# A change to a kernel

A Trainium2 kernel in Tile. Each change is traced through the code before it is run; then its result is given, and at the end why.

## The inputs

From the reference program:

~~~python
kernel_name = 'mk_adj_preln_d2_adj_512_771476'
def setup_inputs(seed: int = 0):
    np.random.seed(seed)
    _w = jnp.asarray
    def _rec_inputs():
        import jax
        import jax.numpy as jnp
        _gk = jax.random.key(seed)
        x = -0.0003929 + 0.9999 * jax.random.normal(jax.random.fold_in(_gk, 1), (64, 256, 512), jnp.float32)
        _a = jax.random.bernoulli(jax.random.fold_in(_gk, 2), 0.015625, (64, 256, 256))
        _a = jnp.logical_or(_a, jnp.eye(256, dtype=bool))
        _af = _a.astype(jnp.float32)
        _af = _af * jax.random.uniform(jax.random.fold_in(_gk, 3), (64, 256, 256), jnp.float32, 0.05, 1)
        adj = _af
        return x, adj
    x, adj = _rec_inputs()
    def _L0_gnn_setup():
        import jax, jax.numpy as jnp
        import numpy as np
        EPS = 1e-06
        key = jax.random.key(seed)
        k1, k2, k3 = jax.random.split(key, 3)
        B, N, F, O = (8, 4096, 512, 512)
        x = jax.random.normal(k1, (B, N, F), dtype=jnp.float32)
        adj = jax.random.uniform(k2, (B, N, N), dtype=jnp.float32)
        W = jax.random.normal(k3, (O, 2 * F), dtype=jnp.float32) * (1.0 / np.sqrt(2 * F))
        return {'x': x, 'adj': adj, 'W': W}
    _L0_gnn_all = _L0_gnn_setup()
    _L0_gnn_in = {k: v for k, v in _L0_gnn_all.items() if k in ('W', )}
    del _L0_gnn_all
    def _L1_gnn_setup():
        import jax, jax.numpy as jnp
        import numpy as np
        B, N, DIN, DOUT, K = (4, 2048, 512, 512, 3)
        key = jax.random.key(seed)
        ks = jax.random.split(key, 8)
        X = jax.random.normal(ks[0], (B, N, DIN), dtype=jnp.float32)
        A = jax.random.uniform(ks[1], (B, N, N), dtype=jnp.float32)
        Wv = jax.random.normal(ks[2], (DIN, DOUT), dtype=jnp.float32) * 0.02
        bv = jax.random.normal(ks[3], (DOUT,), dtype=jnp.float32) * 0.02
        aw = jax.random.normal(ks[4], (2 * DOUT, 1), dtype=jnp.float32) * 0.05
        ab = jax.random.normal(ks[5], (1,), dtype=jnp.float32) * 0.05
        Wk = jax.random.normal(ks[6], (K, DIN, DOUT), dtype=jnp.float32) * 0.02
        bk = jax.random.normal(ks[7], (K, DOUT), dtype=jnp.float32) * 0.02
        return {'X': X, 'A': A, 'Wv': Wv, 'bv': bv, 'aw': aw, 'ab': ab, 'Wk': Wk, 'bk': bk}
    _L1_gnn_all = _L1_gnn_setup()
    _L1_gnn_in = {k: v for k, v in _L1_gnn_all.items() if k in ('Wv', 'bv', 'aw', 'ab', 'Wk', 'bk', )}
    del _L1_gnn_all
    return {
        "x": x,
        "adj": adj,
        "L0_gnn_W": _L0_gnn_in["W"],
        "L1_gnn_Wv": _L1_gnn_in["Wv"],
        "L1_gnn_bv": _L1_gnn_in["bv"],
        "L1_gnn_aw": _L1_gnn_in["aw"],
        "L1_gnn_ab": _L1_gnn_in["ab"],
        "L1_gnn_Wk": _L1_gnn_in["Wk"],
        "L1_gnn_bk": _L1_gnn_in["bk"],
    }
~~~

## The kernel

This version passes the check below.

~~~python
from contextlib import ExitStack
import concourse.bass as bass
import concourse.tile as tile
from concourse import mybir
from concourse.masks import make_identity
from concourse._compat import with_exitstack
FP = mybir.dt.float32
BF = mybir.dt.bfloat16
AF = mybir.ActivationFunctionType
ALU = mybir.AluOpType
AX = mybir.AxisListType
P = 128
Q = 32
LN_EPS = 1e-5
DEG_EPS = 1e-6
SUM_EPS = 1e-12
SLOPE = 0.2
def bcast(ap, offset, n):
    return bass.AP(tensor=ap.tensor, offset=ap.offset + offset, ap=[[0, P], [1, n]])
@with_exitstack
def gnn_two_layers(ctx: ExitStack, tc: tile.TileContext, x, adj, w0, wv, bv, aw, ab, wk, bk, out):
    nc = tc.nc
    G, N, F = x.shape
    NC, FC, NW = N // P, F // P, wk.shape[0]
    assert N == NC * P and F == FC * P == 512 and NC == 2 and NW == 3
    half = F // 2
    HW = half + 2
    const = ctx.enter_context(tc.tile_pool(name="const", bufs=1))
    loads = ctx.enter_context(tc.tile_pool(name="loads", bufs=3))
    early = ctx.enter_context(tc.tile_pool(name="early", bufs=2))
    small = ctx.enter_context(tc.tile_pool(name="small", bufs=4))
    dram = ctx.enter_context(tc.tile_pool(name="dram", bufs=2, space=bass.MemoryType.DRAM))
    X, A = {}, {}
    def load(g, what):
        if what is X:
            X[g] = loads.tile([P, NC, F], FP, name="x")
            nc.sync.dma_start(X[g], x[g].rearrange("(c p) f -> p c f", p=P))
        else:
            A[g] = loads.tile([P, NC, N], FP, name="a", bufs=4)
            nc.sync.dma_start(A[g], adj[g].rearrange("(c p) j -> p c j", p=P))
    names = ("b11", "b21", "b22", "t1", "t2", "t3", "t4")
    def forms(name, width):
        return {k: const.tile([P, FC // 2, width], FP, name=f"{name}_{k}") for k in names}
    B0, B1, B2 = forms("l0", F), forms("l1", F), forms("l1s", HW)
    bk_sb = const.tile([P, F], FP, name="bk_sb")
    c0 = const.tile([P, 1], FP, name="c0")
    ident = const.tile([P, P], FP, name="ident")
    mhalf = const.tile([P, NC], FP, name="mhalf")
    zero = const.tile([P, F], BF, name="zero")
    def combine(b, b12):
        nc.vector.tensor_sub(b["t1"], b12, b["b11"])
        yield
        nc.vector.tensor_sub(b["t2"], b["b22"], b["t1"])
        yield
        nc.vector.tensor_sub(b["t3"], b["b22"], b12)
        yield
        nc.vector.tensor_sub(b["t4"], b["b21"], b["t2"])
        yield
    def weights_l0(w0_sb, sp, spp):
        b12 = sp.tile([P, FC // 2, F], FP, name="l0_b12")
        for oc in range(FC):
            for side in range(2):
                pt = spp.tile([P, FC, P], FP, name="tr")
                for k in range(FC):
                    kc = side * FC + k
                    nc.tensor.transpose(pt[:, k, :], w0_sb[oc][:, kc * P : (kc + 1) * P], ident)
                put = nc.scalar.copy if side else nc.vector.tensor_copy
                for kh, to in enumerate((b12, B0["b22"]) if side else (B0["b11"], B0["b21"])):
                    put(to[:, :, oc * P : (oc + 1) * P], pt[:, 2 * kh : 2 * kh + 2, :])
        for _ in combine(B0, b12):
            pass
    def flipped_on_pe(src, width, pool, spp, name):
        t = pool.tile([P, width // P, P, NC], FP, name=name, bufs=1)
        for c in range(NC):
            pt = spp.tile([P, FC, P], FP, name="tr")
            for k in range(width // P):
                nc.tensor.transpose(pt[:, k, :], src[:, c, k * P : (k + 1) * P], ident)
            (nc.scalar.copy if c else nc.vector.tensor_copy)(t[:, :, :, c], pt[:, : width // P, :])
        return t
    def weights_l1():
        aw_sb, *wv_sb, b12 = (work.tile([P, 2, F], FP, name=n, bufs=3 if n == "x1" else 1) for n in ("x1", "u", "o", "q1"))
        b12s = work.tile([P, NC, 2, HW], FP, name="e", bufs=2).rearrange("p c s w -> p (c s) w")[:, : FC // 2, :]
        scr, bv_sb = (work.tile([P, F], FP, name=n) for n in ("z0", "z1"))
        biases = [work.tile([P, F], FP, name=n) for n in ("m16_1", "m167_1", "tt")]
        vc = small.tile([P, 2, FC], FP, name="vc", bufs=1)
        cc = small.tile([P, 2], FP, name="cc", bufs=1)
        ab_sb = small.tile([P, 1], FP, name="ab_sb", bufs=1)
        src = [wk[k].rearrange("(h c p) o -> h p c o", p=P, h=2) for k in range(NW)]
        nc.sync.dma_start(aw_sb.rearrange("p s f -> p (s f)"), bcast(aw, 0, 2 * F))
        for h in range(2):
            nc.sync.dma_start(wv_sb[h], wv.rearrange("(h c p) o -> h p c o", p=P, h=2)[h])
        yield
        halves = ((b12s, 0, 1), (B2["b22"], 1, 1), (B2["b11"], 0, 0), (B2["b21"], 1, 0))
        for to, kh, col in halves:
            nc.sync.dma_start(to[:, :, :half], src[0][kh][:, :, col * half : (col + 1) * half])
            nc.gpsimd.memset(to[:, :, half + 1], 0.0)
        yield
        for to, k, kh in ((b12, 2, 0), (B1["b22"], 2, 1), (B1["b11"], 1, 0), (B1["b21"], 1, 1)):
            nc.sync.dma_start(to, src[k][kh])
        yield
        for c in range(FC):
            for s in range(2):
                nc.vector.scalar_tensor_tensor(scr, wv_sb[c // 2][:, c % 2, :], 1.0, aw_sb[:, s, :], op0=ALU.mult,
                                               op1=ALU.mult, accum_out=vc[:, s, c : c + 1])
            yield
        for to, kh, col in halves:
            nc.vector.tensor_copy(to[:, :, half], vc[:, col, 2 * kh : 2 * kh + 2])
        yield
        yield from combine(B2, b12s)
        nc.sync.dma_start(bv_sb, bcast(bv, 0, F))
        nc.sync.dma_start(ab_sb, bcast(ab, 0, 1))
        for k in range(NW):
            nc.sync.dma_start(biases[k], bcast(bk, k * F, F))
        yield
        for s in range(2):
            nc.vector.scalar_tensor_tensor(scr, bv_sb, 1.0, aw_sb[:, s, :], op0=ALU.mult, op1=ALU.mult,
                                           accum_out=cc[:, s : s + 1])
        nc.vector.scalar_tensor_tensor(c0, cc[:, 0:1], cc[:, 1:2], ab_sb, op0=ALU.add, op1=ALU.add)
        yield
        yield from combine(B1, b12)
        nc.vector.tensor_add(bk_sb, biases[0], biases[1])
        nc.vector.tensor_add(bk_sb, bk_sb, biases[2])
        yield
    def norm_relu(src, to):
        stats = small.tile([P, NC, 6], FP, name="stats")
        mv = small.tile([P, NC, 2], FP, name="mv")
        for c in range(NC):
            nc.vector.bn_stats(stats[:, c, :], src[:, c, :])
            nc.vector.bn_aggr(mv[:, c, :], stats[:, c, :])
            if c == 0:
                yield
        ve = small.tile([P, NC], FP, name="ve")
        nc.gpsimd.tensor_scalar(ve, mv[:, :, 1], LN_EPS, None, op0=ALU.add)
        rstd = small.tile([P, NC], FP, name="rstd")
        nc.gpsimd.tensor_tensor(rstd, ve, mhalf, op=ALU.pow)
        yield
        nmr = small.tile([P, NC], FP, name="nmr")
        nc.vector.scalar_tensor_tensor(nmr, mv[:, :, 0], -1.0, rstd, op0=ALU.mult, op1=ALU.mult)
        for c in range(NC):
            nc.scalar.activation(to[:, c, :], src[:, c, :], AF.Relu, bias=nmr[:, c : c + 1],
                                 scale=rstd[:, c : c + 1])
            yield
    class Flip:
        def __init__(self, width, name):
            self.width, self.name = width, name
            self.turned = early.tile([P, width // Q, Q, NC], FP, name=f"turned{width}", bufs=2 if width == N else 1)
            self.d = dram.tile([width, P // Q, Q * NC], FP, name="d" + name)
        def turn(self, src, c=slice(None)):
            nc.vector.transpose(self.turned.rearrange("p b r c -> p c b r")[:, c],
                                src.rearrange("p c (b s) -> p c b s", s=Q)[:, c])
        def put(self):
            for q in range(P // Q):
                nc.sync.dma_start(self.d[:, q, :].rearrange("(b s) m -> s b m", s=Q),
                                  self.turned[q * Q : (q + 1) * Q].rearrange("p b r c -> p b (r c)"))
        def get(self, pool, bufs=1):
            t = pool.tile([P, self.width // P, P, NC], FP, name=self.name, bufs=bufs)
            nc.sync.dma_start(t.rearrange("p k n c -> p k (n c)"),
                              self.d.rearrange("(k p) q m -> p k (q m)", p=P))
            return t
    def blocks(ht, pool, name, bufs=1):
        a11, a12, a21, a22 = (ht[:, 2 * k : 2 * k + 2, :, c] for c in range(2) for k in range(2))
        s1, s2, s3, s4 = (pool.tile([P, 2, P], FP, name=f"{name}_s{i}", bufs=bufs) for i in range(1, 5))
        nc.gpsimd.tensor_add(s1, a21, a22)
        nc.gpsimd.tensor_sub(s2, s1, a11)
        nc.gpsimd.tensor_sub(s3, a11, a21)
        nc.gpsimd.tensor_sub(s4, a12, s2)
        return a11, a12, a22, s1, s2, s3, s4
    def matmul(ps, lhs, rhs, start, stop):
        nc.tensor.matmul(ps, lhs, rhs, start=start, stop=stop, skip_group_check=True)
    def seven(a, b, banks, width, name, c12, c22, c11=None, c21=None):
        a11, a12, a22, s1, s2, s3, s4 = a
        p, r, d = (bank[:, :width] for bank in banks)
        def add(ps, lhs, rhs, start=False):
            for k in range(FC // 2):
                matmul(ps, lhs[:, k, :], rhs[:, k, :], start and k == 0, k == FC // 2 - 1)
        add(p, a11, b["b11"], True)
        nc.scalar.copy(r, p)
        yield
        add(p, s2, b["t2"])
        nc.scalar.copy(d, p)
        m16 = work.tile([P, width], FP, name=f"m16_{name}")
        nc.scalar.copy(m16, p)
        yield
        add(r, a12, b["b21"])
        if c11 is not None:
            nc.scalar.copy(c11, r)
        yield
        add(d, s3, b["t3"])
        m167 = work.tile([P, width], FP, name=f"m167_{name}")
        nc.scalar.copy(m167, d)
        yield
        add(p, s1, b["t1"], True)
        nc.vector.tensor_add(c22, p, m167)
        yield
        add(d, a22, b["t4"])
        if c21 is not None:
            nc.scalar.copy(c21, d)
        yield
        add(p, s4, b["b22"])
        nc.vector.tensor_add(c12, p, m16)
        yield
    def spread(accs, lt, rhs):
        for k in reversed(range(NC)):
            for c in range(NC):
                matmul(accs[c], lt[:, k, :, c], rhs[:, k, :], False, k == 0)
            yield
    H0T, ANT, X1, H1T, E, TT, Q1, SJI = ({} for _ in range(8))
    def scaled(a):
        deg = small.tile([P, NC], FP, name="deg")
        nc.vector.tensor_reduce(deg, a, AX.X, ALU.add)
        rdeg = small.tile([P, NC], FP, name="rdeg")
        nc.vector.tensor_scalar_max(deg, deg, DEG_EPS)
        nc.vector.reciprocal(rdeg, deg)
        an = early.tile([P, NC, N], FP, name="an", bufs=2)
        for c in range(NC):
            nc.scalar.mul(an[:, c, :], a[:, c, :], rdeg[:, c : c + 1])
        return an
    def prepare(g):
        h = early.tile([P, NC, F], FP, name="h", bufs=1)
        yield from norm_relu(X[g], h)
        flip = Flip(F, "h0t")
        flip.turn(h, 0)
        yield
        flip.turn(h, 1)
        flip.put()
        yield
        an = scaled(A[g])
        yield
        flip_a = Flip(N, "ant")
        flip_a.turn(an)
        flip_a.put()
        yield
        ht = flip.get(early)
        yield
        H0T[g] = blocks(ht, early, "h0t")
        yield
        ANT[g] = flip_a.get(early)
        yield
    def layer0(g):
        q = work.tile([P, NC, F], FP, name="q0")
        yield from seven(H0T.pop(g), B0, banks0, F, "0", q[:, 0, :], q[:, 1, :])
        steps = spread(banks0[1:], ANT.pop(g), q)
        next(steps)
        yield
        next(steps)
        x, x1 = X.pop(g), work.tile([P, NC, F], FP, name="x1", bufs=3)
        for c in range(NC):
            nc.vector.scalar_tensor_tensor(x1[:, c, :], banks0[1 + c], 0.0, x[:, c, :], op0=ALU.max, op1=ALU.add)
        X1[g] = x1
        yield
    def turn1(g):
        h = early.tile([P, NC, F], FP, name="h", bufs=1)
        yield from norm_relu(X1[g], h)
        flip = Flip(F, "h1t")
        flip.turn(h, 0)
        yield
        flip.turn(h, 1)
        flip.put()
        yield
        ht = flip.get(work, 2)
        yield
        H1T[g] = blocks(ht, work, "h1t", 2)
        yield
    def own(g):
        e = E[g] = work.tile([P, NC, 2, HW], FP, name="e", bufs=2)
        yield from seven(H1T[g], B2, [banks0[0]] + banks2, HW, "s", e[:, 0, 1, :], e[:, 1, 1, :],
                         e[:, 0, 0, :], e[:, 1, 0, :])
        sj = small.tile([P, NC], FP, name="sj")
        nc.vector.tensor_copy(sj, e[:, :, 0, half])
        si = small.tile([P, 2, NC], FP, name="si")
        nc.vector.tensor_scalar(si[:, 0, :], e[:, :, 1, half], c0, None, op0=ALU.add)
        nc.vector.tensor_scalar(si[:, 1, :], si[:, 0, :], SLOPE, None, op0=ALU.mult)
        SJI[g] = sj, si
        yield
    def transition(g):
        sj, si = SJI.pop(g)
        d = dram.tile([P, NC], FP, name="ds")
        nc.sync.dma_start(d, sj)
        yield
        row = work.tile([P, P, NC], FP, name="row")
        nc.sync.dma_start(row.rearrange("p n c -> p (n c)"),
                          d.rearrange("p c -> (p c)").rearrange("(o n) -> o n", o=1).to_broadcast([P, N]))
        yield
        z = [work.tile([P, NC, N], FP, name=f"z{i}") for i in range(2)]
        for i, scale in enumerate((1.0, SLOPE)):
            for c in range(NC):
                nc.scalar.activation(z[i][:, c, :].rearrange("p (c n) -> p c n", c=NC),
                                     row.rearrange("p n c -> p c n"), AF.Exp, bias=si[:, i, c : c + 1], scale=scale)
            yield
        nc.vector.tensor_max(z[0], z[0], z[1])
        yield
        tot = small.tile([P, NC], FP, name="tot")
        for c in range(NC):
            nc.vector.scalar_tensor_tensor(z[1][:, c, :], z[0][:, c, :], 1.0, A[g][:, c, :], op0=ALU.mult,
                                           op1=ALU.mult, accum_out=tot[:, c : c + 1])
        del A[g]
        yield
        rtot = small.tile([P, NC], FP, name="rtot")
        nc.vector.tensor_scalar(tot, tot, SUM_EPS, None, op0=ALU.add)
        nc.vector.reciprocal(rtot, tot)
        t = early.tile([P, NC, N], FP, name="an", bufs=2)
        for c in range(NC):
            nc.scalar.mul(t[:, c, :], z[1][:, c, :], rtot[:, c : c + 1])
        yield
        flip = Flip(N, "tt")
        flip.turn(t)
        flip.put()
        yield
        TT[g] = flip.get(work)
        yield
    def pair(g):
        q = Q1[g] = work.tile([P, NC, F], FP, name="q1")
        yield from seven(H1T.pop(g), B1, banks1, F, "1", q[:, 0, :], q[:, 1, :])
    def twice(g):
        e, tt, x1, q = E.pop(g), TT.pop(g), X1.pop(g), Q1.pop(g)
        def seed(c):
            nc.vector.tensor_add(banks1[c].rearrange("p (s f) -> p s f", s=2), e[:, c, :, :half],
                                 bk_sb.rearrange("p (s f) -> p s f", s=2))
        u = work.tile([P, NC, F], FP, name="u")
        steps = spread(banks1[1:], tt, q)
        seed(0)
        next(steps)
        yield
        next(steps)
        for c in range(NC):
            nc.scalar.copy(u[:, c, :], banks1[1 + c])
        yield
        seed(1)
        yield
        o = work.tile([P, NC, F], FP, name="o")
        for c in range(NC):
            for k in range(NC):
                matmul(banks1[c], tt[:, k, :, c], u[:, k, :], False, k == NC - 1)
            nc.vector.scalar_tensor_tensor(o[:, c, :], banks1[c], 0.0, x1[:, c, :], op0=ALU.max, op1=ALU.add)
            yield
        nc.sync.dma_start(out[g].rearrange("(c p) f -> p c f", p=P), o)
        yield
    def loads_of(g):
        for what in (X, A):
            load(g, what)
            yield
    def first(sp, spp):
        load(0, X)
        w0_sb = [sp.tile([P, 2 * F], FP, name=f"w0_sb{oc}") for oc in range(FC)]
        for oc in range(FC):
            nc.sync.dma_start(w0_sb[oc], w0[oc * P : (oc + 1) * P, :])
        load(0, A)
        for what in (X, A):
            load(1, what)
        make_identity(nc, ident)
        nc.gpsimd.memset(mhalf, -0.5)
        nc.gpsimd.memset(zero, 0.0)
        h = early.tile([P, NC, F], FP, name="h", bufs=1)
        for _ in norm_relu(X[0], h):
            pass
        H0T[0] = blocks(flipped_on_pe(h, F, early, spp, "h0t"), early, "h0t")
        weights_l0(w0_sb, sp, spp)
        ANT[0] = flipped_on_pe(scaled(A[0]), N, early, spp, "ant")
    TURN = ("EWU NL NEU mUIWL NL NNU NEL EWNU EUL ENL ENL EWP WNL L IO MP MO MP WO MP EMO NMP WO WP O WO MOP")
    LAST = "mEU UE UO UO U UO P O EEP O EEP O EEP OOO eP E eP P u ue ueu eu uep ep ep ep ep p p V V V V V V"
    def run(order, pieces):
        for step in order.replace(" ", ""):
            next(pieces.get(step, iter(())), None)
    with tc.manual_schedule(engines={getattr(mybir.EngineType, e) for e in ("PE", "DVE", "Activation", "Pool", "SP")}):
        with tc.tile_pool(name="setup", bufs=1) as sp, \
                tc.tile_pool(name="setup_ps", bufs=3, space=bass.MemoryType.PSUM) as spp:
            first(sp, spp)
        work = ctx.enter_context(tc.tile_pool(name="work", bufs=1))
        psum = ctx.enter_context(tc.tile_pool(name="psum", bufs=1, space=bass.MemoryType.PSUM))
        banks0 = [psum.tile([P, F], FP, name=f"bank0_{i}") for i in range(3)]
        banks1 = [psum.tile([P, F], FP, name=f"bank1_{i}") for i in range(3)]
        banks2 = [psum.tile([P, F], FP, name=f"bank2_{i}") for i in range(2)]
        for bank in banks0[1:] + banks1[1:] + banks2:
            nc.tensor.matmul(bank, zero[:, :P], zero, start=True, stop=True)
        norms, w = {}, weights_l1()
        for g in range(G):
            norms[g] = turn1(g)
            run(TURN, {"I": loads_of(g + 2) if g + 2 < G else iter(()), "N": prepare(g + 1) if g + 1 < G else iter(()),
                       "L": layer0(g), "M": norms[g], "W": w,
                       **({"m": norms.pop(g - 1), "O": own(g - 1)} if g > 0 else {}),
                       **({"E": transition(g - 2), "P": pair(g - 2)} if g > 1 else {}),
                       **({"U": twice(g - 3)} if g > 2 else {})})
        run(LAST, {"m": norms.pop(G - 1), "U": twice(G - 3), "E": transition(G - 2), "P": pair(G - 2),
                   "O": own(G - 1), "u": twice(G - 2), "e": transition(G - 1), "p": pair(G - 1), "V": twice(G - 1)})
_INS = ["x", "adj", "L0_gnn_W", "L1_gnn_Wv", "L1_gnn_bv", "L1_gnn_aw", "L1_gnn_ab", "L1_gnn_Wk", "L1_gnn_bk"]
_OUTS = [((64, 256, 512), "float32")]
def kernel(**inputs):
    import numpy as _np
    import concourse.bacc as _bacc
    import concourse.tile as _tile
    from concourse import mybir as _mybir
    from concourse.bass_utils import run_bass_kernel_spmd as _run
    nc = _bacc.Bacc("TRN2", target_bir_lowering=False, num_devices=1)
    arrays, args = {}, []
    for name in _INS:
        a = _np.ascontiguousarray(inputs[name])
        arrays[f"in_{name}_dram"] = a
        args.append(nc.dram_tensor(f"in_{name}_dram", a.shape, _mybir.dt.from_np(a.dtype), kind="ExternalInput").ap())
    for i, (shape, dtype) in enumerate(_OUTS):
        dt = _mybir.dt.from_np(_np.dtype(dtype))
        args.append(nc.dram_tensor(f"out_{i}_dram", shape, dt, kind="ExternalOutput").ap())
    with _tile.TileContext(nc) as tc:
        gnn_two_layers(tc, *args)
    r = _run(nc, [arrays], core_ids=[0])
    got = tuple(r.results[0][f"out_{i}_dram"] for i in range(len(_OUTS)))
    return got[0]
~~~

## The check

Each version is built for the chip and then run in the instruction-level simulator with its race detector on. The run must end, and the outputs must be finite and agree with the reference within bounds. A version can fail by a data race, a semaphore race, a deadlock, NaN or inf, wrong values, a read of memory that it has not written, or a refusal by the build. The simulator fills memory that was never written with NaN and refuses most reads of bytes that still belong to an earlier tile. Tile gives a tile its slot at its first write; tiles of one tag take their slots in the order in which the code first writes them, while other ready work may be reordered; a deadlock over slots is found when the kernel is built.

## Change 1, to the kernel above

~~~diff
--- before.py
+++ after.py
@@ -1,3 +1,4 @@
+import itertools
 from contextlib import ExitStack
 import concourse.bass as bass
 import concourse.tile as tile
@@ -29,6 +30,11 @@
     loads = ctx.enter_context(tc.tile_pool(name="loads", bufs=3))
     early = ctx.enter_context(tc.tile_pool(name="early", bufs=2))
     small = ctx.enter_context(tc.tile_pool(name="small", bufs=4))
+    work = ctx.enter_context(tc.tile_pool(name="work", bufs=1))
+    psum = ctx.enter_context(tc.tile_pool(name="psum", bufs=1, space=bass.MemoryType.PSUM))
+    banks0 = [psum.tile([P, F], FP, name=f"bank0_{i}") for i in range(3)]
+    banks1 = [psum.tile([P, F], FP, name=f"bank1_{i}") for i in range(3)]
+    banks2 = [psum.tile([P, F], FP, name=f"bank2_{i}") for i in range(2)]
     dram = ctx.enter_context(tc.tile_pool(name="dram", bufs=2, space=bass.MemoryType.DRAM))
     X, A = {}, {}
     def load(g, what):
@@ -47,49 +53,47 @@
     ident = const.tile([P, P], FP, name="ident")
     mhalf = const.tile([P, NC], FP, name="mhalf")
     zero = const.tile([P, F], BF, name="zero")
-    def combine(b, b12):
-        nc.vector.tensor_sub(b["t1"], b12, b["b11"])
-        yield
-        nc.vector.tensor_sub(b["t2"], b["b22"], b["t1"])
-        yield
-        nc.vector.tensor_sub(b["t3"], b["b22"], b12)
-        yield
-        nc.vector.tensor_sub(b["t4"], b["b21"], b["t2"])
-        yield
-    def weights_l0(w0_sb, sp, spp):
-        b12 = sp.tile([P, FC // 2, F], FP, name="l0_b12")
-        for oc in range(FC):
-            for side in range(2):
-                pt = spp.tile([P, FC, P], FP, name="tr")
-                for k in range(FC):
-                    kc = side * FC + k
-                    nc.tensor.transpose(pt[:, k, :], w0_sb[oc][:, kc * P : (kc + 1) * P], ident)
-                put = nc.scalar.copy if side else nc.vector.tensor_copy
-                for kh, to in enumerate((b12, B0["b22"]) if side else (B0["b11"], B0["b21"])):
-                    put(to[:, :, oc * P : (oc + 1) * P], pt[:, 2 * kh : 2 * kh + 2, :])
-        for _ in combine(B0, b12):
-            pass
-    def flipped_on_pe(src, width, pool, spp, name):
-        t = pool.tile([P, width // P, P, NC], FP, name=name, bufs=1)
-        for c in range(NC):
-            pt = spp.tile([P, FC, P], FP, name="tr")
-            for k in range(width // P):
-                nc.tensor.transpose(pt[:, k, :], src[:, c, k * P : (k + 1) * P], ident)
-            (nc.scalar.copy if c else nc.vector.tensor_copy)(t[:, :, :, c], pt[:, : width // P, :])
+    def combine(b, b12, eng=(nc.vector,) * 4):
+        for e, to, x, y in zip(eng, ("t3", "t1", "t2", "t4"), ("b22", None, "b22", "b21"), (None, "b11", "t1", "t2")):
+            e.tensor_sub(b[to], b12 if x is None else b[x], b12 if y is None else b[y])
+            yield
+    def turned_on_pe(blocks, banks):
+        for i in range(0, len(blocks), FC):
+            pt = next(banks).rearrange("p (k n) -> p k n", k=FC)
+            for k, block in enumerate(blocks[i : i + FC]):
+                nc.tensor.transpose(pt[:, k, :], block, ident)
+            yield pt
+    def weights_l0(w0_sb, b12, banks):
+        for side, to in enumerate(((B0["b11"], B0["b21"]), (b12, B0["b22"]))):
+            pts = turned_on_pe([w0_sb[oc][:, (side * FC + k) * P :][:, :P] for oc in range(FC) for k in range(FC)], banks)
+            for oc, pt in enumerate(pts):
+                for kh in range(2):
+                    (nc.scalar.copy if oc % 2 else nc.vector.tensor_copy)(to[kh][:, :, oc * P : (oc + 1) * P],
+                                                                         pt[:, 2 * kh : 2 * kh + 2, :])
+    def flipped_on_pe(src, width, banks, pool, name, bufs=1):
+        t = pool.tile([P, width // P, P, NC], FP, name=name, bufs=bufs)
+        for c in range(NC):
+            for pt in turned_on_pe([src[:, c, k * P : (k + 1) * P] for k in range(width // P)], banks):
+                (nc.scalar.copy if c else nc.vector.tensor_copy)(t[:, :, :, c], pt[:, : width // P, :])
         return t
+    def spare(name, bufs=1):
+        return work.tile([P, 2, F], FP, name=name, bufs=bufs).rearrange("p s f -> p (s f)")
     def weights_l1():
-        aw_sb, *wv_sb, b12 = (work.tile([P, 2, F], FP, name=n, bufs=3 if n == "x1" else 1) for n in ("x1", "u", "o", "q1"))
-        b12s = work.tile([P, NC, 2, HW], FP, name="e", bufs=2).rearrange("p c s w -> p (c s) w")[:, : FC // 2, :]
+        aw_sb = spare("x1", 4).rearrange("p (s f) -> p s f", s=2)
+        wv_sb = [work.tile([P, NC, 2, HW], FP, name="e", bufs=2).rearrange("p c s w -> p (c s w)")[:, : 2 * F]
+                 .rearrange("p (c f) -> p c f", c=2) for _ in range(2)]
+        b12s = spare("u")[:, : FC // 2 * HW].rearrange("p (c w) -> p c w", w=HW)
+        b12 = spare("o").rearrange("p (c f) -> p c f", f=F)
         scr, bv_sb = (work.tile([P, F], FP, name=n) for n in ("z0", "z1"))
-        biases = [work.tile([P, F], FP, name=n) for n in ("m16_1", "m167_1", "tt")]
+        two = work.tile([P, FC, P, NC], FP, name="h1t", bufs=2).rearrange("p k n c -> p (k n c)")
+        biases = [two[:, :F], two[:, F:], work.tile([P, F], FP, name="tt")]
         vc = small.tile([P, 2, FC], FP, name="vc", bufs=1)
         cc = small.tile([P, 2], FP, name="cc", bufs=1)
         ab_sb = small.tile([P, 1], FP, name="ab_sb", bufs=1)
         src = [wk[k].rearrange("(h c p) o -> h p c o", p=P, h=2) for k in range(NW)]
-        nc.sync.dma_start(aw_sb.rearrange("p s f -> p (s f)"), bcast(aw, 0, 2 * F))
+        nc.sync.dma_start(aw_sb, bcast(aw, 0, 2 * F))
         for h in range(2):
             nc.sync.dma_start(wv_sb[h], wv.rearrange("(h c p) o -> h p c o", p=P, h=2)[h])
-        yield
         halves = ((b12s, 0, 1), (B2["b22"], 1, 1), (B2["b11"], 0, 0), (B2["b21"], 1, 0))
         for to, kh, col in halves:
             nc.sync.dma_start(to[:, :, :half], src[0][kh][:, :, col * half : (col + 1) * half])
@@ -97,31 +101,35 @@
         yield
         for to, k, kh in ((b12, 2, 0), (B1["b22"], 2, 1), (B1["b11"], 1, 0), (B1["b21"], 1, 1)):
             nc.sync.dma_start(to, src[k][kh])
-        yield
-        for c in range(FC):
-            for s in range(2):
-                nc.vector.scalar_tensor_tensor(scr, wv_sb[c // 2][:, c % 2, :], 1.0, aw_sb[:, s, :], op0=ALU.mult,
-                                               op1=ALU.mult, accum_out=vc[:, s, c : c + 1])
-            yield
-        for to, kh, col in halves:
-            nc.vector.tensor_copy(to[:, :, half], vc[:, col, 2 * kh : 2 * kh + 2])
-        yield
-        yield from combine(B2, b12s)
         nc.sync.dma_start(bv_sb, bcast(bv, 0, F))
         nc.sync.dma_start(ab_sb, bcast(ab, 0, 1))
         for k in range(NW):
             nc.sync.dma_start(biases[k], bcast(bk, k * F, F))
         yield
+        sums = combine(B1, b12, (nc.gpsimd,) * 4)
+        for c in range(FC):
+            next(sums)
+            for s in range(2):
+                nc.vector.scalar_tensor_tensor(scr, wv_sb[c // 2][:, c % 2, :], 1.0, aw_sb[:, s, :], op0=ALU.mult,
+                                               op1=ALU.mult, accum_out=vc[:, s, c : c + 1])
+            yield
+        for to, kh, col in halves:
+            nc.vector.tensor_copy(to[:, :, half], vc[:, col, 2 * kh : 2 * kh + 2])
+        yield from combine(B2, b12s)
         for s in range(2):
             nc.vector.scalar_tensor_tensor(scr, bv_sb, 1.0, aw_sb[:, s, :], op0=ALU.mult, op1=ALU.mult,
                                            accum_out=cc[:, s : s + 1])
         nc.vector.scalar_tensor_tensor(c0, cc[:, 0:1], cc[:, 1:2], ab_sb, op0=ALU.add, op1=ALU.add)
-        yield
-        yield from combine(B1, b12)
         nc.vector.tensor_add(bk_sb, biases[0], biases[1])
         nc.vector.tensor_add(bk_sb, bk_sb, biases[2])
         yield
-    def norm_relu(src, to):
+    def finished(steps):
+        while True:
+            try:
+                next(steps)
+            except StopIteration as end:
+                return end.value
+    def norm_relu(src):
         stats = small.tile([P, NC, 6], FP, name="stats")
         mv = small.tile([P, NC, 2], FP, name="mv")
         for c in range(NC):
@@ -136,10 +144,12 @@
         yield
         nmr = small.tile([P, NC], FP, name="nmr")
         nc.vector.scalar_tensor_tensor(nmr, mv[:, :, 0], -1.0, rstd, op0=ALU.mult, op1=ALU.mult)
-        for c in range(NC):
-            nc.scalar.activation(to[:, c, :], src[:, c, :], AF.Relu, bias=nmr[:, c : c + 1],
+        h = early.tile([P, NC, F], FP, name="h", bufs=1)
+        for c in range(NC):
+            nc.scalar.activation(h[:, c, :], src[:, c, :], AF.Relu, bias=nmr[:, c : c + 1],
                                  scale=rstd[:, c : c + 1])
             yield
+        return h
     class Flip:
         def __init__(self, width, name):
             self.width, self.name = width, name
@@ -216,8 +226,7 @@
             nc.scalar.mul(an[:, c, :], a[:, c, :], rdeg[:, c : c + 1])
         return an
     def prepare(g):
-        h = early.tile([P, NC, F], FP, name="h", bufs=1)
-        yield from norm_relu(X[g], h)
+        h = yield from norm_relu(X[g])
         flip = Flip(F, "h0t")
         flip.turn(h, 0)
         yield
@@ -236,21 +245,21 @@
         yield
         ANT[g] = flip_a.get(early)
         yield
-    def layer0(g):
-        q = work.tile([P, NC, F], FP, name="q0")
-        yield from seven(H0T.pop(g), B0, banks0, F, "0", q[:, 0, :], q[:, 1, :])
-        steps = spread(banks0[1:], ANT.pop(g), q)
+    def layer0(g, banks=None, name="0"):
+        banks = banks or banks0
+        q = work.tile([P, NC, F], FP, name=f"q{name}")
+        yield from seven(H0T.pop(g), B0, banks, F, name, q[:, 0, :], q[:, 1, :])
+        steps = spread(banks[1:], ANT.pop(g), q)
         next(steps)
         yield
         next(steps)
-        x, x1 = X.pop(g), work.tile([P, NC, F], FP, name="x1", bufs=3)
-        for c in range(NC):
-            nc.vector.scalar_tensor_tensor(x1[:, c, :], banks0[1 + c], 0.0, x[:, c, :], op0=ALU.max, op1=ALU.add)
+        x, x1 = X.pop(g), work.tile([P, NC, F], FP, name="x1", bufs=4)
+        for c in range(NC):
+            nc.vector.scalar_tensor_tensor(x1[:, c, :], banks[1 + c], 0.0, x[:, c, :], op0=ALU.max, op1=ALU.add)
         X1[g] = x1
         yield
     def turn1(g):
-        h = early.tile([P, NC, F], FP, name="h", bufs=1)
-        yield from norm_relu(X1[g], h)
+        h = yield from norm_relu(X1[g])
         flip = Flip(F, "h1t")
         flip.turn(h, 0)
         yield
@@ -261,9 +270,9 @@
         yield
         H1T[g] = blocks(ht, work, "h1t", 2)
         yield
-    def own(g):
+    def own(g, p=None):
         e = E[g] = work.tile([P, NC, 2, HW], FP, name="e", bufs=2)
-        yield from seven(H1T[g], B2, [banks0[0]] + banks2, HW, "s", e[:, 0, 1, :], e[:, 1, 1, :],
+        yield from seven(H1T[g], B2, [p or banks0[0]] + banks2, HW, "s", e[:, 0, 1, :], e[:, 1, 1, :],
                          e[:, 0, 0, :], e[:, 1, 0, :])
         sj = small.tile([P, NC], FP, name="sj")
         nc.vector.tensor_copy(sj, e[:, :, 0, half])
@@ -272,7 +281,7 @@
         nc.vector.tensor_scalar(si[:, 1, :], si[:, 0, :], SLOPE, None, op0=ALU.mult)
         SJI[g] = sj, si
         yield
-    def transition(g):
+    def transition(g, tr_banks=None):
         sj, si = SJI.pop(g)
         d = dram.tile([P, NC], FP, name="ds")
         nc.sync.dma_start(d, sj)
@@ -302,11 +311,14 @@
         for c in range(NC):
             nc.scalar.mul(t[:, c, :], z[1][:, c, :], rtot[:, c : c + 1])
         yield
-        flip = Flip(N, "tt")
-        flip.turn(t)
-        flip.put()
-        yield
-        TT[g] = flip.get(work)
+        if tr_banks:
+            TT[g] = flipped_on_pe(t, N, tr_banks, work, "tt")
+        else:
+            flip = Flip(N, "tt")
+            flip.turn(t)
+            flip.put()
+            yield
+            TT[g] = flip.get(work)
         yield
     def pair(g):
         q = Q1[g] = work.tile([P, NC, F], FP, name="q1")
@@ -339,49 +351,68 @@
         for what in (X, A):
             load(g, what)
             yield
-    def first(sp, spp):
+    def set_bits(banks):
+        for bank in banks:
+            nc.tensor.matmul(bank, zero[:, :P], zero, start=True, stop=True)
+    def first(tr_banks):
         load(0, X)
-        w0_sb = [sp.tile([P, 2 * F], FP, name=f"w0_sb{oc}") for oc in range(FC)]
+        w0_sb = [spare(*n) for n in (("x1", 4), ("q1",), ("u",), ("o",))]
         for oc in range(FC):
             nc.sync.dma_start(w0_sb[oc], w0[oc * P : (oc + 1) * P, :])
-        load(0, A)
-        for what in (X, A):
-            load(1, what)
+        for g, what in ((1, X), (0, A), (1, A)):
+            load(g, what)
         make_identity(nc, ident)
         nc.gpsimd.memset(mhalf, -0.5)
         nc.gpsimd.memset(zero, 0.0)
-        h = early.tile([P, NC, F], FP, name="h", bufs=1)
-        for _ in norm_relu(X[0], h):
-            pass
-        H0T[0] = blocks(flipped_on_pe(h, F, early, spp, "h0t"), early, "h0t")
-        weights_l0(w0_sb, sp, spp)
-        ANT[0] = flipped_on_pe(scaled(A[0]), N, early, spp, "ant")
-    TURN = ("EWU NL NEU mUIWL NL NNU NEL EWNU EUL ENL ENL EWP WNL L IO MP MO MP WO MP EMO NMP WO WP O WO MOP")
-    LAST = "mEU UE UO UO U UO P O EEP O EEP O EEP OOO eP E eP P u ue ueu eu uep ep ep ep ep p p V V V V V V"
+        set_bits(banks0[1:] + banks1[1:])
+        h = finished(norm_relu(X[0]))
+        H0T[0] = blocks(flipped_on_pe(h, F, tr_banks, early, "h0t"), early, "h0t")
+        b12 = spare("q0").rearrange("p (c f) -> p c f", f=F)
+        weights_l0(w0_sb, b12, tr_banks)
+        sums = combine(B0, b12, (nc.gpsimd,) + (nc.vector,) * 3)
+        for _ in range(3):
+            next(sums)
+        yield
+        next(sums)
+        yield
+        ANT[0] = flipped_on_pe(scaled(A[0]), N, tr_banks, early, "ant")
+        yield
+    def second(tr_banks):
+        h = yield from norm_relu(X[1])
+        t = flipped_on_pe(h, F, tr_banks, work, "h1t", 2)
+        yield
+        H0T[1] = blocks(t, work, "h1t", 2)
+        yield
+        ANT[1] = flipped_on_pe(scaled(A[1]), N, tr_banks, early, "ant")
+        set_bits(banks2)
+        yield
+    TURN = "EU NL NEU mUIL NL NNU NEL ENU EUL ENL ENL EP NL L IO MP MO MP O MP EMO NMP O P O O MOP"
+    FIRST = (
+        "F IIWWA SSA FA SSA FSSA QB QA B QA QQB A QQA ISB aB aQWB QaWB QaWaB WB "
+        "aQWIC bWC bWRC aC bWRaC bWC bWC "
+        "bIORC bROPC ROP RcOP RcbOP RcOP RcOOE cRP cRP "
+        "EDo cDo NEEDo EENDo cEDo NEDo NDoo eNEDk INeDk EdeNzU deNU eUkU kUdk dkNeUkp NeNp edkIp Nep dIp dp p "
+    )
+    LAST = "mEU UE UO UO U UO EEP O EEP O EP OEP OOO eP eP P u uee ue ue u ue up ep p p p p p V V V V V V"
     def run(order, pieces):
         for step in order.replace(" ", ""):
             next(pieces.get(step, iter(())), None)
     with tc.manual_schedule(engines={getattr(mybir.EngineType, e) for e in ("PE", "DVE", "Activation", "Pool", "SP")}):
-        with tc.tile_pool(name="setup", bufs=1) as sp, \
-                tc.tile_pool(name="setup_ps", bufs=3, space=bass.MemoryType.PSUM) as spp:
-            first(sp, spp)
-        work = ctx.enter_context(tc.tile_pool(name="work", bufs=1))
-        psum = ctx.enter_context(tc.tile_pool(name="psum", bufs=1, space=bass.MemoryType.PSUM))
-        banks0 = [psum.tile([P, F], FP, name=f"bank0_{i}") for i in range(3)]
-        banks1 = [psum.tile([P, F], FP, name=f"bank1_{i}") for i in range(3)]
-        banks2 = [psum.tile([P, F], FP, name=f"bank2_{i}") for i in range(2)]
-        for bank in banks0[1:] + banks1[1:] + banks2:
-            nc.tensor.matmul(bank, zero[:, :P], zero, start=True, stop=True)
-        norms, w = {}, weights_l1()
-        for g in range(G):
-            norms[g] = turn1(g)
+        norms = {g: turn1(g) for g in range(G)}
+        tr_banks = itertools.cycle([banks1[0], *banks2])
+        run(FIRST, {"F": first(tr_banks), "S": second(itertools.cycle(banks2)), "W": weights_l1(),
+                    "I": itertools.chain(*map(loads_of, range(2, 6))), "A": layer0(0), "B": layer0(1, banks1, "1"),
+                    "z": map(set_bits, [[banks1[0]]]), "C": layer0(2), "D": layer0(3), "Q": prepare(2), "R": prepare(3), "N": prepare(4),
+                    "a": norms[0], "b": norms[1], "c": norms[2], "d": norms[3], "O": own(0), "o": own(1, banks1[0]),
+                    "k": own(2), "P": pair(0), "p": pair(1), "E": transition(0), "e": transition(1), "U": twice(0)})
+        for g in range(4, G):
             run(TURN, {"I": loads_of(g + 2) if g + 2 < G else iter(()), "N": prepare(g + 1) if g + 1 < G else iter(()),
-                       "L": layer0(g), "M": norms[g], "W": w,
-                       **({"m": norms.pop(g - 1), "O": own(g - 1)} if g > 0 else {}),
-                       **({"E": transition(g - 2), "P": pair(g - 2)} if g > 1 else {}),
-                       **({"U": twice(g - 3)} if g > 2 else {})})
-        run(LAST, {"m": norms.pop(G - 1), "U": twice(G - 3), "E": transition(G - 2), "P": pair(G - 2),
-                   "O": own(G - 1), "u": twice(G - 2), "e": transition(G - 1), "p": pair(G - 1), "V": twice(G - 1)})
+                       "L": layer0(g), "M": norms[g], "m": norms[g - 1], "O": own(g - 1), "E": transition(g - 2),
+                       "P": pair(g - 2), "U": twice(g - 3)})
+        tr_banks = itertools.cycle(banks0[1:])
+        run(LAST, {"m": norms[G - 1], "U": twice(G - 3), "E": transition(G - 2, tr_banks), "P": pair(G - 2),
+                   "O": own(G - 1), "u": twice(G - 2), "e": transition(G - 1, tr_banks), "p": pair(G - 1),
+                   "V": twice(G - 1)})
 _INS = ["x", "adj", "L0_gnn_W", "L1_gnn_Wv", "L1_gnn_bv", "L1_gnn_aw", "L1_gnn_ab", "L1_gnn_Wk", "L1_gnn_bk"]
 _OUTS = [((64, 256, 512), "float32")]
 def kernel(**inputs):
~~~

### Trace

1. The hunks in order.
 - Imports: `itertools`.
 - Pools: `work`, `psum` and the eight banks open before the setup; pools `setup` and `setup_ps` go.
 - `combine`: reordered to t3, t1, t2, t4, with a choice of engine.
 - `turned_on_pe`, `weights_l0`, `flipped_on_pe`: transposes go into rotating banks.
 - `weights_l1`: staging moves to tags x1, e, u, o, h1t, tt, z0, z1; 11 steps.
 - `norm_relu`: allocates and returns `h`.
 - `layer0`, `own`, `transition`: take bank arguments; x1 has 4 slots.
 - `first`, `second`, `FIRST`, `LAST`, `set_bits`: a new prologue for g=0..3 and a PE transpose in the tail.

2. `combine` by hand: t3=b22-b12, t1=b12-b11, t2=b22-t1, t4=b21-t2. These are the old formulas. t3 needs no earlier t. `first` calls `next(sums)` three times, then once after a yield. Layer 0 reads t4 only at its sixth step.

3. `weights_l0` index: the list is ordered oc then k, cut in groups of FC=4, so group oc holds k=0..3 of `(side*FC+k)*P`. Destinations are (b11,b21) and (b12,b22), as before. `flipped_on_pe` at width 256 fills two of four blocks and reads only `pt[:, : width // P, :]`.

4. Step counts: prepare 11, turn1 8, layer0 9, own 8, pair 7, transition 9 (8 with `tr_banks`), twice 6, weights_l1 11, second 7, first 3. In `FIRST` the opening runs F1 I1 I2 W1 W2 A1 S1 S2 A2 F2 A3 S3 S4 A4 F3 S5 S6 A5 Q1 B1 Q2 A6 B2 Q3 A7 Q4 Q5 B3 A8 Q6 Q7 A9 I3 S7 B4. F2 (t4) precedes A6, F3 (ANT[0]) precedes A8, S6 (H0T[1]) precedes B1, and S7 (ANT[1]) precedes B8.

5. The middle: a6 Q11 W7 I4 C1, b1 W8 C2, b2 W9 R1 C3, a7 C4, b3 W10 R2 a8 C5, b4 W11 C6, b5 C7, b6 I5 O1 R3 C8, b7 R4 O2 P1 C9. O1 follows a8 (H1T[0]) and W10 (B2 sums). P1 pops H1T[0] only after O1 has read it. c1 comes after C9 and d1 after D9, so X1 exists each time. `d` gets seven steps; the eighth is the `m` of g=4, ahead of that turn's O.

6. Written-bits are the sharp point. The Trainium skill's PSUM page says a first-flag matmul clears the bits of the whole bank, so four transposes leave only the last block's columns set. Do accumulating users meet clear bits? banks0[1:] and banks1[1:] are set in F1 and no prologue transpose touches them. banks2 get transposes until S7, which ends with `set_bits(banks2)`; O1 is later. banks1[0] is transposed into, then started by layer0(1) and pair(0) at full width. own(1) then starts it at width 258, leaving 254 columns clear. `"z": map(set_bits, [[banks1[0]]])` runs after o8 and just before U1's `seed(0)`. That line restores every column, so U4's add onto the seed is an add.

7. Live data in shared banks: pair(0) ends at P7 before o1 takes banks1[0], while C11 and C21 stay in banks1[1:]. z writes only banks1[0], which is dead after o7. p1 follows U6. On banks0[0], O1 follows C7, D1 follows O8 and k1 follows D8. banks2 serve own(0), own(1) and own(2) strictly in turn.

8. Slots. x1 order is w0, aw, X1[0], X1[1], X1[2] on w0's slot, X1[3] on aw's (last read W11, before D9), X1[4] after U5. e: two wv tiles, own(0), own(1), then own(2), whose first write k3 follows U3, the last read of E[0]. ant: S7 follows A9, Q11 follows B9, R11 follows C9. q0: b12 is read last by t1, before A5 writes. A[4] at I6 follows E6, and A[5] at I8 follows e6. X[3], X[4] and X[5] each follow the releasing layer0.

9. Can a slot wait point later in the code? h1t: `two` is read at W11, yet a7 (SP) precedes W11 and may need that slot. Between them DVE runs b3, W10, R2, C5 and W11. None needs an SP transfer after a7, and Pool's R2 work precedes a8. So a7 can wait without a cycle. Similarly d7 may wait for p6 on PE; p5 and p6 need nothing from SP after d7.

10. `h`, one slot: S5 reads h(1) before Q3; Q6 precedes a3, a6 precedes b3, b6 precedes R3, R6 precedes c3, c6 precedes N3, N6 precedes d3. turned512 follows the same order.

11. The tail. `LAST`: U has six steps before P1; E8 yields TT[62] before u1; O8 precedes e1; u5 precedes e8, which rewrites `tt`; p1 follows u6 and p7 precedes V1. Transposes there clear bits in banks0[1:], but no layer0 remains and own(63) uses banks0[0] and banks2. TURN minus W is the old string.

12. Space in bytes per partition: const about 75552, loads 20480, early 26624, small about 1632, work about 74880. The sum is about 199168 against about 212992. PSUM takes eight banks exactly. The Pool subtractions use SBUF operands only.

13. Views: `b12s` is 516 of 1024 elements as [P,2,258]; wv is 1024 of 1032. One operand pair differs in shape: `nc.sync.dma_start(aw_sb, bcast(aw, 0, 2 * F))` now has a [P,2,512] destination and a [P,1024] source, where the old line flattened it. The element order and count agree, so the bytes are right if the builder takes it. The Trainium skill does not say whether shapes must match, and no printed line shows a check, so this stays an open risk of refusal.

14. Weighing: order, slots, banks and bits all close. The riskiest new access is U4's accumulation on banks1[0] after own(1)'s narrow start, closed by the `z` step. The remaining doubt is the shape pair of step 13. The forecast is that the version should pass.

Verdict before the run: it passes the check (chance of passing: 77 in 100).

### Result

The version passed the check. It also gave the right result on a Trainium2 chip.

## Why change 1 passed

A near version deadlocked:

~~~text
DeadlockException: Deadlock detected!
Tile h_501 (needed by I-531, InstActivation from kernel.py::141) is waiting for a slot of tag 'h' (without tag= or offset=, a tile's tag is its name) of pool 'early' (bufs=1); all of that tag's slots are held by h_486.
If the tiles on a line above must be live at the same time, raise bufs= for their tag or give some of them another tag.
  line 419, in kernel: with _tile.TileContext(nc) as tc:
~~~

From that version to this one (the hunks that bear on the fault; 12 others are left out):

~~~diff
--- before.py
+++ after.py
@@ -138,8 +145,10 @@
         nmr = small.tile([P, NC], FP, name="nmr")
         nc.vector.scalar_tensor_tensor(nmr, mv[:, :, 0], -1.0, rstd, op0=ALU.mult, op1=ALU.mult)
-        for c in range(NC):
-            nc.scalar.activation(to[:, c, :], src[:, c, :], AF.Relu, bias=nmr[:, c : c + 1],
+        h = early.tile([P, NC, F], FP, name="h", bufs=1)
+        for c in range(NC):
+            nc.scalar.activation(h[:, c, :], src[:, c, :], AF.Relu, bias=nmr[:, c : c + 1],
                                  scale=rstd[:, c : c + 1])
             yield
+        return h
     class Flip:
         def __init__(self, width, name):
@@ -218,6 +227,5 @@
         return an
     def prepare(g):
-        h = early.tile([P, NC, F], FP, name="h", bufs=1)
-        yield from norm_relu(X[g], h)
+        h = yield from norm_relu(X[g])
         flip = Flip(F, "h0t")
         flip.turn(h, 0)
@@ -252,6 +260,5 @@
         yield
     def turn1(g):
-        h = early.tile([P, NC, F], FP, name="h", bufs=1)
-        yield from norm_relu(X1[g], h)
+        h = yield from norm_relu(X1[g])
         flip = Flip(F, "h1t")
         flip.turn(h, 0)
@@ -380,7 +388,11 @@
         yield
     TURN = "EU NL NEU mUIL NL NNU NEL ENU EUL ENL ENL EP NL L IO MP MO MP O MP EMO NMP O P O O MOP"
-    FIRST = ("F DDWWA SSA FA SSA FSSA QB QA B QA QQB A QQA SWB aWB QaWB QaQWB aaWWB WWB"
-             "aQHWC bWWC bRWC bRWaC bRRaHC RbOC RbPOC RbOPC ROPOC RPORO RbOEP cIoP cIoEP co EEco coEE co EEcoEo")
-    LAST = "mEU UE UO UO U UO P O EEP O EEP O EEP OOO eP E eP P u ue ueu eu uep ep ep ep ep p p V V V V V V"
+    FIRST = (
+        "F IIWWA SSA FA SSA FSSA QB QA B QA QQB A QQA ISB aB aQWB QaWB QaWaB WB "
+        "aQWIC bWC bWRC aC bWRaC bWC bWC "
+        "bIORC bROPC ROP RcOP RcbOP RcOP RcOOE cRP cRP "
+        "EDo cDo NEEDo EENDo cEDo NEDo NDoo eNEDk INeDk EdeNzU deNU eUkU kUdk dkNeUkp NeNp edkIp Nep dIp dp p "
+    )
+    LAST = "mEU UE UO UO U UO EEP O EEP O EP OEP OOO eP eP P u uee ue ue u ue up ep p p p p p V V V V V V"
     def run(order, pieces):
         for step in order.replace(" ", ""):
~~~

The easiest break is the single slot of tag `h` (`bufs=1`), shared by `prepare` and `turn1`. Each generator first writes `h` in its third step and last reads it in its sixth, at `flip.turn(h, 1)`.

In this version `FIRST` has "bWC bWRC aC bWRaC bWC bWC bIORC": b6 precedes R3 in the last group. So the transposes that free `turn1(1)`'s tile come before the activation of `prepare(3)`.

The near version had "bWWC bRWC bRWaC bRRaHC RbOC RbPOC". There b3 and b4 fill `h`, then R3 writes the next `h` while b5 and b6 are still to come. In "RbOC" R5 stands before b5, so on the VectorE R5's transpose waits for R3's activation, while b5 and b6, which would release the slot, wait behind R5. That is a cycle.

The message names tag `h`, the waiting `InstActivation` I-531, and `h_501` waiting for `h_486`. These are likely the tiles of R and b, as the message does not name the generators. The rule comes from the message and from `manual_schedule`'s written order: one slot cannot make this cycle where the last read stands before the next first write. The move of the `tile()` call into `norm_relu` changes no slot order, since the slot is taken at the first write.

The trace in hindsight. The forecast was right. Step 10 decided it: "b6 precedes R3", along with Q6 before a3, a6 before b3, R6 before c3, c6 before N3 and N6 before d3, all recounted from `FIRST`.

The recounts agree: 11 steps in `weights_l1`, 254 clear columns (512-258), 199168 bytes, U6 before p1, u5 before e8.

Step 13 left one guess, whether the builder takes a [P,2,512] destination with a [P,1024] source. The pass settles it: the build accepts the pair and the values are right. Step 9's slot waits on `h1t` are also settled as free of a cycle. The trace named no second fault.

To carry over. When a hand-ordered schedule interleaves generators that share a one-slot tag, count each one's steps and check that the last read of one tile precedes the first write of the next. Where it does not, look for a later-needed read queued behind an instruction that depends on the waiting write.
